# A change to a kernel

A Trainium2 kernel in raw Bass. Each change is traced through the code before it is run; then its result is given, and at the end why.

## The inputs

The reference program's inputs, by name, type and shape:

~~~text
x: float32 [16, 64, 256]
ctx_2048: float32 [16, 64, 256]
mask_BxS2_bk0: bool [16, 64]
g_xattn: float32 [2]
g_ffn: float32 [2]
L0_xattn_w: float32 [256]
L0_xattn_u: float32 [256]
L0_ffn_w_gate_up: float32 [2048, 256]
L0_ffn_w_proj: float32 [256, 1024]
L1_ffn_weight: float32 [256, 256]
L1_ffn_weight_scale: float32 []
L1_ffn_bias: float32 [256]
~~~

## The kernel

This version passes the check below. Parts that the changes do not touch are left out, as marked.

~~~python
from contextlib import ExitStack
import concourse.bass as bass
from concourse import mybir
from concourse.alu_op_type import AluOpType as ALU
ACT = mybir.ActivationFunctionType
AX_X = mybir.AxisListType.X
F32 = mybir.dt.float32
BF16 = mybir.dt.bfloat16
FP16 = mybir.dt.float16
U16 = mybir.dt.uint16
U8 = mybir.dt.uint8
P = 128
LN_EPS = 1e-5
RMS_EPS = 2.0 ** -23
GROUP = 64
SCALE_MIN = 1e-8
WARM_UP = 32
WARM_FFN = 8
WARM_TAIL = 8
WARM_LAST = 10
WEIGHT_CAP = 2.0 ** 59
FP8_MAX = 448.0
# ... lines 23 to 25 left out
MASKED = 1e30
def gated_blocks(nc, x, ctx_in, mask, g_xattn, g_ffn, w_decay, u_bonus, w_gate_up, w_proj,
                 w_lin, w_lin_scale, b_lin, out):
    B, T, C = x.shape
    H = w_proj.shape[1]
    NTOK = B * T
    TILES = NTOK // P
    CHUNKS = 2
    TPC = TILES // CHUNKS
    CT = TPC * P
    BPC = B // CHUNKS
    CH = C // P
    HT = H // P
    RG = 4
    PAIRS = 6
    PARTS = [(0, TPC, 2), (TPC, TPC // 2, 4), (TPC + TPC // 2, TPC // 2, 6)]
    GU_PAIRS = 4
    assert (C, T, H, CT) == (256, 64, 1024, 512)
    with ExitStack() as ctx:
        def sb(name, shape, dt=F32):
            return ctx.enter_context(nc.sbuf_tensor(name, shape, dt))
        def sem(name):
            return ctx.enter_context(nc.semaphore(name))
        ps = ctx.enter_context(nc.psum_tensor("ps", [P, 8, 512], F32))
        xs = sb("xs", [P, TILES, C])
# ... lines 51 to 61 left out
        ident = sb("ident", [P, P])
        group_ones = sb("group_ones", [P, P], BF16)
        group_pick = sb("group_pick", [P, 2], BF16)
        ones_col = sb("ones_col", [P, 1])
        minus_half = sb("minus_half", [P, TPC])
        t_row = sb("t_row", [1, CT], BF16)
        w_row = sb("w_row", [1, C])
        ngrow = sb("ngrow", [1, C])
        ngres = sb("ngres", [1, C])
        ngres2 = sb("ngres2", [1, C])
        ngparts = sb("ngparts", [1, 3, C], BF16)
        wcol = sb("wcol", [P, CH])
        ucol = sb("ucol", [P, CH])
        guard = sb("guard", [P, CH])
        decay_in = sb("decay_in", [P, CH])
        decay = sb("decay", [P, CH])
        bonus = sb("bonus", [P, CH])
        gates = sb("gates", [P, 4])
        tg = sb("tg", [P, 4])
        dec = sb("dec", [P, CH, CT])
        GR = sb("GR", [P, 2, CHUNKS * CH, BPC, T])
        Gs, R = GR[:, 0, :, :, :], GR[:, 1, :, :, :]
        GV = sb("GV", [P, CHUNKS * CH, BPC, T])
        SV = sb("SV", [P, CHUNKS * CH, CT])
# ... lines 86 to 98 left out
        pexp = sb("pexp", [P, 1])
        pscale = sb("pscale", [P, 1])
        rms_eps = sb("rms_eps", [P, 1])
        sil = sb("sil", [P, 2, CT])
        hbuf = sb("hbuf", [P, 2, CT])
        sq = sb("sq", [P, 2, CT])
        sqsum = sb("sqsum", [P, CHUNKS, CT])
        msq = sb("msq", [P, CHUNKS, TPC])
        rinv = sb("rinv", [P, CHUNKS, TPC])
        rcoef = sb("rcoef", [P, CHUNKS, TPC])
        mask_u8 = sb("mask_u8", [P, TILES, T], U8)
        mask_f = sb("mask_f", [P, TILES, T])
        mask_add = sb("mask_add", [P, TILES, T])
        valid = sb("valid", [P, TILES])
        sc = sb("sc", [P, TILES, T])
        scs = sb("scs", [P, TILES, T])
        smax = sb("smax", [P, TILES])
        ssum = sb("ssum", [P, TILES])
        sinv = sb("sinv", [P, TILES])
        scoef = sb("scoef", [P, TILES])
        E = sb("E", [P, TILES, P])
        bias_bc = sb("bias_bc", [P, C])
        bias_g = sb("bias_g", [P, C])
        wls = sb("wls", [P, 1])
        wls_tg = sb("wls_tg", [P, 1])
        wl = sb("wl", [P, CH, C])
        wl_parts = sb("wl_parts", [P, 3, CH, C], BF16)
        amax = sb("amax", [P, len(PARTS)])
        amax1 = sb("amax1", [P, 1])
# ... lines 128 to 133 left out
        ET = wp_raw[:, 0, :]
# ... lines 135 to 138 left out
        squares = [sq[:, 0, :], sq[:, 1, :], S1[:, 1, :], S1[:, 3, :]]
        num = GV
        y = SV
        xn3T = den.rearrange("p (a b) t -> p a (b t)", a=CH)
        xq = wabs[:, 0:2, :]
        res = xs
        in_x = [sem("in_x0"), sem("in_x1")]
        in_ctx = [sem("in_ctx0"), sem("in_ctx1")]
        in_wgu = [sem(f"in_wgu{i}") for i in range(RG)]
        in_wp = sem("in_wp")
        in_wlin = sem("in_wlin")
        in_cols = sem("in_cols")
        in_gates = sem("in_gates")
        in_wls = sem("in_wls")
        in_mask = sem("in_mask")
        in_bias = sem("in_bias")
        ident_0 = sem("ident_0")
        ident_ready = sem("ident_ready")
        const_ready = sem("const_ready")
        group_0 = sem("group_0")
        group_ready = sem("group_ready")
        edges_ready = sem("edges_ready")
# ... lines 161 to 164 left out
        tg_ready = sem("tg_ready")
# ... lines 166 to 233 left out
        bias_ready = sem("bias_ready")
# ... lines 235 to 244 left out
        x_t = x.rearrange("b t c -> (b t) c").rearrange("(i p) c -> p i c", p=P)
        ctx_t = ctx_in.rearrange("b t c -> (b t) c").rearrange("(i p) c -> p i c", p=P)
        out_t = out.rearrange("b t c -> (b t) c").rearrange("(i p) c -> p i c", p=P)
        wgu_t = w_gate_up.rearrange("(g r p) c -> g p r c", g=RG, p=P)
        wp_t = w_proj.rearrange("(d p) h -> p d h", p=P)
        wlin_t = w_lin.rearrange("(o p) i -> p o i", p=P)
        mask_t = mask.rearrange("(i two) m -> two i m", two=2)
        ROW_GROUPS = [0, 2, 1, 3]
        def act_scales(p):
            return p + 1 if p == 0 else p
        LAST_ORDER = (0, 1, 3, 2)
        def by_half(a):
            return a.rearrange("p (c t) -> p c t", c=CH)
        def xqt_block(k):
            return by_half(xqt[:, k, :])
        def xqm_block(k):
            return by_half(xqm[:, k, :])
        def xq_block(k):
            return xq[:, :, 2 * k * P:2 * (k + 1) * P]
        block = ctx.enter_context(nc.Block())
        @block.sync
        def _(sp):
            for h in range(CHUNKS):
                sp.dma_start(xs[:, h * TPC:(h + 1) * TPC, :], x_t[:, h * TPC:(h + 1) * TPC, :]).then_inc(in_x[h], 16)
                if h == 0:
                    sp.dma_start(w_row[:, :], w_decay.rearrange("(a c) -> a c", a=1)).then_inc(in_cols, 16)
                    with nc.allow_non_contiguous_dma(reason="256 channel values onto the partitions"):
                        sp.dma_start(wcol[:, :], w_decay.rearrange("(c p) -> p c", p=P)).then_inc(in_cols, 16)
                        sp.dma_start(ucol[:, :], u_bonus.rearrange("(c p) -> p c", p=P)).then_inc(in_cols, 16)
                sp.dma_start(ctx_sb[:, h * TPC:(h + 1) * TPC, :], ctx_t[:, h * TPC:(h + 1) * TPC, :]).then_inc(in_ctx[h], 16)
                g = ROW_GROUPS[h]
                sp.dma_start(wgu_raw[:, g, :, :], wgu_t[g]).then_inc(in_wgu[g], 16)
            for g in ROW_GROUPS[2:]:
                sp.dma_start(wgu_raw[:, g, :, :], wgu_t[g]).then_inc(in_wgu[g], 16)
            sp.dma_start(wp_raw[:, :, :], wp_t).then_inc(in_wp, 16)
            sp.dma_start(wlin_raw[:, :, :], wlin_t).then_inc(in_wlin, 16)
            sp.dma_start(bias_bc[:, :], b_lin.partition_broadcast(P)).then_inc(in_bias, 16)
            for s in range(2):
                sp.dma_start(mask_u8[64 * s:64 * s + 64, :, :], mask_t[s].partition_broadcast(64)).then_inc(in_mask, 16)
            for k in range(4):
                sp.wait_ge(fin_ready, k + 1)
                sp.dma_start(out_t[:, 2 * k:2 * k + 2, :], res[:, 2 * k:2 * k + 2, :]).then_inc(out_done, 16)
            sp.wait_ge(out_done, 64)
        @block.gpsimd
        def _(pool):
            own = [0]
            def link(ins):
                own[0] += 1
                ins.then_inc(own_p, 1)
                pool.wait_ge(own_p, own[0])
            pool.memset(ident[:, :], 0.0).then_inc(ident_0, 1)
            pool.wait_ge(ident_0, 1)
            pool.affine_select(out=ident[:, :], in_=ident[:, :], compare_op=ALU.not_equal, fill=1.0, base=0,
                               pattern=[[-1, P]], channel_multiplier=1).then_inc(ident_ready, 1)
            pool.memset(minus_half[:, :], -0.5)
            pool.iota(t_row[:, :], pattern=[[0, BPC], [1, T]], base=0, channel_multiplier=0,
                      allow_small_or_imprecise_dtypes=True)
            pool.memset(ones_col[:, :], 1.0).then_inc(const_ready, 1)
            pool.memset(Gs[:, :, :, 0:1], 0.0)
            pool.memset(GV[:, :, :, 0:1], 0.0)
            pool.memset(R[:, :, :, 0:1], 1.0).then_inc(edges_ready, 1)
            pool.memset(dec[:, :, :], 1.0).then_inc(dec_0, 1)
            pool.wait_ge(dec_0, 1)
            pool.memset(dec.rearrange("p c (b t) -> p c b t", t=T)[:, :, :, 0:1], 0.0).then_inc(dec_0, 1)
            def power_and_shift(stage, first, n, count):
                tiles = slice(first, first + n)
                pool.wait_ge(mv_ready[stage], count)
                link(pool.tensor_scalar(ve[:, stage, tiles], mv[:, stage, tiles, 1], LN_EPS, 1.0, ALU.add, ALU.mult))
                link(pool.tensor_tensor(rstd[:, stage, tiles], ve[:, stage, tiles], minus_half[:, 0:n], ALU.pow))
                link(pool.tensor_scalar(nmean[:, tiles], mv[:, stage, tiles, 0], -1.0, 0.0, ALU.mult, ALU.add))
                pool.tensor_tensor(shift[:, tiles], nmean[:, tiles], rstd[:, stage, tiles],
                                   ALU.mult).then_inc(rstd_ready[stage], 1)
            def power(stage, first, n, count):
                tiles = slice(first, first + n)
                pool.wait_ge(mv_ready[stage], count)
                link(pool.tensor_scalar(ve[:, stage, tiles], mv[:, stage, tiles, 1], LN_EPS, 1.0, ALU.add, ALU.mult))
                pool.tensor_tensor(rstd[:, stage, tiles], ve[:, stage, tiles], minus_half[:, 0:n],
                                   ALU.pow).then_inc(rstd_ready[stage], 1)
            def wkv_products(k):
                h, c = k // CH, k % CH
                v = ctxT[:, c, h * CT:(h + 1) * CT].rearrange("p (b t) -> p b t", t=T)
                pool.wait_ge(ctxT_ready, k + 1)
                pool.wait_ge(G_ready, k + 1)
                pool.tensor_tensor(GV[:, k, :, 1:T], Gs[:, k, :, 1:T], v[:, :, 0:T - 1], ALU.mult).then_inc(GV_ready, 1)
            def wkv_out(k):
                pool.wait_ge(Rv_ready, k + 1)
                pool.tensor_tensor(num[:, k, :, :], num[:, k, :, :], SV[:, k, :].rearrange("p (b t) -> p b t", t=T),
                                   ALU.add).then_inc(num_ready, 1)
                pool.wait_ge(num_ready, k + 1)
                pool.wait_ge(inv_ready, k + 1)
                pool.tensor_tensor(y[:, k, :], num[:, k, :, :].rearrange("p b t -> p (b t)"), den[:, k, :],
                                   ALU.mult).then_inc(y_ready, 1)
# ... lines 337 to 339 left out
            for c in range(CH):
                pool.tensor_scalar(dec[:, c, :], dec[:, c, :], decay[:, c:c + 1], 0.0, ALU.mult,
                                   ALU.add).then_inc(dec_ready, 1)
            pool.memset(E[:, :, :], 0.0)
            power(0, TPC, TPC, 2)
            wkv_products(0)
            wkv_products(1)
            wkv_out(0)
            wkv_out(1)
            wkv_products(2)
            wkv_products(3)
            pool.wait_ge(in_mask, 32)
            link(pool.tensor_scalar(mask_f[:, :, :], mask_u8[:, :, :], 1.0, 0.0, ALU.mult, ALU.add))
            pool.tensor_scalar(mask_add[:, :, :], mask_f[:, :, :], -1.0, MASKED, ALU.add, ALU.mult).then_inc(const_ready, 1)
            power_and_shift(1, 0, TPC, 1)
            pool.wait_ge(in_wls, 16)
            pool.wait_ge(tg_ready, 1)
            pool.tensor_tensor(wls_tg[:, :], wls[:, :], tg[:, 3:4], ALU.mult).then_inc(wls_ready, 1)
            pool.wait_ge(gmax_ready, 1)
            pool.partition_all_reduce(gmax_all[:, :], gmax[:, :], P, bass.bass_isa.ReduceOp.max).then_inc(gmax_done, 1)
            pool.wait_ge(in_bias, 16)
            pool.tensor_scalar(bias_g[:, :], bias_bc[:, :], tg[:, 3:4], 0.0, ALU.mult, ALU.add).then_inc(bias_ready, 1)
            def weight_part(n):
                if n == 0:
                    pool.wait_ge(wl_f, 1)
                    ins = pool.tensor_scalar(wl_parts[:, 0, :, :], wl[:, :, :], 1.0, 0.0, ALU.mult, ALU.add)
                elif n == 1:
                    ins = pool.tensor_tensor(wl_res[:, 0, :, :], wl[:, :, :], wl_parts[:, 0, :, :], ALU.subtract)
                elif n == 2:
                    ins = pool.tensor_scalar(wl_parts[:, 1, :, :], wl_res[:, 0, :, :], 1.0, 0.0, ALU.mult, ALU.add)
                else:
                    ins = pool.tensor_tensor(wl_parts[:, 2, :, :], wl_res[:, 0, :, :], wl_parts[:, 1, :, :], ALU.subtract)
                ins.then_inc(wl_ready, 1)
            def sum_squares(h):
                for j in range(HT):
                    pool.wait_ge(sq_ready, h * HT + j + 1)
                    if j == 0:
                        pool.tensor_scalar(sqsum[:, h, :], squares[0], 1.0, 0.0, ALU.mult, ALU.add).then_inc(sqsum_ready, 1)
                    else:
                        pool.wait_ge(sqsum_ready, h * HT + j)
                        pool.tensor_tensor(sqsum[:, h, :], sqsum[:, h, :], squares[j % 4], ALU.add).then_inc(sqsum_ready, 1)
                    if h == 0 and j == 1:
                        wkv_out(2)
# ... lines 383 to 393 left out
            def rms_power(h):
                pool.wait_ge(msq_ready, h + 1)
                pool.tensor_tensor(rinv[:, h, :], msq[:, h, :], minus_half[:, :], ALU.pow).then_inc(rinv_ready, 1)
            def part_power(stage, q):
                power(stage, PARTS[q][0], PARTS[q][1], q + 1)
# ... lines 399 to 406 left out
            pool.wait_ge(amax_ready, 1)
            pool.partition_all_reduce(amax_all[:, :], amax1[:, :], P, bass.bass_isa.ReduceOp.max).then_inc(amax_done, 1)
            pool.wait_ge(xqf_ready, 1)
            pool.wait_ge(xqm_ready, 1)
            pool.tensor_tensor(xqt_block(3), xqt_block(3), xqm_block(3), ALU.add).then_inc(xqs_ready, 1)
            pool.wait_ge(xqs_ready, 1)
            pool.tensor_tensor(xq_block(3), xqt_block(3), xqm_block(3), ALU.subtract).then_inc(xq_ready[1], 1)
        @block.scalar
        def _(act):
            act.dma_start(gates[:, 0:2], g_xattn.partition_broadcast(P)).then_inc(in_gates, 16)
            act.dma_start(gates[:, 2:4], g_ffn.partition_broadcast(P)).then_inc(in_gates, 16)
            act.dma_start(wls[:, :], w_lin_scale.partition_broadcast(P)).then_inc(in_wls, 16)
            act.wait_ge(in_gates, 32)
            act.activation(tg[:, :], gates[:, :], ACT.Tanh).then_inc(tg_ready, 1)
            act.preload_act_table_set("natural_log_exp_and_others")
            act.wait_ge(cols_ready, 1)
            act.activation(decay[:, :], decay_in[:, :], ACT.Exp).then_inc(decay_exp, 1)
            def front_values(h):
                for c in range(CH):
                    act.wait_ge(vT_ready, CH * h + c + 1)
                    act.activation(ctxT[:, c, h * CT:(h + 1) * CT], ps[:, 2 + c, :], ACT.Copy).then_inc(ctxT_ready, 1)
            def front_keys(h):
                if h == 0:
                    act.wait_ge(edges_ready, 1)
                for c in range(CH):
                    k = CH * h + c
                    kps = ps[:, c, :].rearrange("p (b t) -> p b t", t=T)
                    act.wait_ge(kT_ready, k + 1)
                    act.activation(Gs[:, k, :, 1:T], kps[:, :, 0:T - 1], ACT.Exp).then_inc(G_ready, 1)
                    act.activation(R[:, k, :, 1:T], kps[:, :, 1:T], ACT.Exp, bias=bonus[:, c:c + 1]).then_inc(R_ready, 1)
            def invert(k):
                act.wait_ge(den_ready, k + 1)
                act.activation(den[:, k, :], den[:, k, :], ACT.Ln).then_inc(ln_den, 1)
                act.wait_ge(ln_den, k + 1)
                act.activation(den[:, k, :], den[:, k, :], ACT.Exp, scale=-1.0).then_inc(inv_ready, 1)
            def ln_apply(stage, first, n, count):
                act.wait_ge(rstd_ready[stage], count)
                for i in range(first, first + n):
                    ins = act.activation(xn[:, i, :], res[:, i, :], ACT.Identity, scale=rstd[:, stage, i:i + 1],
                                         bias=shift[:, i:i + 1])
                ins.then_inc(xn_ready_act, 1)
            def weights_in(p):
                act.wait_ge(wT_ps, p + 1)
                act.activation(wT[:, p, :], ps[:, 4:6, :].rearrange("p a b -> p (a b)"), ACT.Copy).then_inc(wT_ready, 1)
            def scales_in(p):
                act.wait_ge(wsum_ps, p + 1)
                act.activation(wscale[:, p, :], ps[:, 6:8, :].rearrange("p a b -> p (a b)"), ACT.Copy,
                               scale=1.0 / GROUP).then_inc(wsc_raw, 1)
            def xn_high(h):
                for c in range(CH):
                    act.wait_ge(xnT_ps, CH * h + c + 1)
                    act.activation(xhi[:, h, c, :], ps[:, 2 + c, :], ACT.Copy).then_inc(xhi_ready, 1)
# ... lines 459 to 480 left out
            def ffn_front(n):
                b = n % 2
                act.wait_ge(gate_ps, n + 1)
                if n >= 2:
                    act.wait_ge(h_ready, n - 1)
                act.activation(sil[:, b, :], ps[:, 4 + 2 * b, :], ACT.Silu).then_inc(sil_ready, 1)
            def ffn_back(n):
                h, j, b = n // HT, n % HT, n % 2
                act.wait_ge(h_ready, n + 1)
                act.activation(hhi[:, h, j, :], hbuf[:, b, :], ACT.Copy).then_inc(hhi_ready, 1)
                if n >= 4:
                    act.wait_ge(sqsum_ready, n - 3)
                act.activation(squares[n % 4], hbuf[:, b, :], ACT.Square).then_inc(sq_ready, 1)
            def columns(q):
                first, n, bank = PARTS[q]
                return slice(first * P, (first + n) * P), n * P, bank
            def linear_weight():
                act.wait_ge(wlT_ps, 1)
                act.wait_ge(wls_ready, 1)
                act.activation(wl[:, :, :].rearrange("p c o -> p (c o)"), ps[:, 3, :], ACT.Copy,
                               scale=wls_tg[:, 0:1]).then_inc(wl_f, 1)
            def q_in(q):
                cols, n, bank = columns(q)
                for c in range(CH):
                    act.wait_ge(qT_ps, CH * q + c + 1)
                    act.activation(qT[:, c, cols], ps[:, bank + c, 0:n], ACT.Copy).then_inc(qT_ready, 1)
# ... lines 507 to 520 left out
            def softmax_exp(h):
                act.wait_ge(scs_ready, h + 1)
                for s in range(2):
                    r = slice(64 * s, 64 * s + 64)
                    act.activation(E[r, h * TPC:(h + 1) * TPC, 64 * s:64 * s + 64], scs[r, h * TPC:(h + 1) * TPC, :],
                                   ACT.Exp).then_inc(E_ready, 1)
            def attn_in(q):
                cols, n, bank = columns(q)
                act.wait_ge(ET_ps, q + 1)
                act.activation(ET[:, cols], ps[:, bank + 1, 0:n], ACT.Copy).then_inc(ET_ready, 1)
            def xn3_in(q):
                cols, n, bank = columns(q)
                for c in range(CH):
                    act.wait_ge(xn3T_ps, CH * q + c + 1)
                    act.activation(xn3T[:, c, cols], ps[:, bank + c, 0:n], ACT.Copy).then_inc(xn3T_ready, 1)
# ... lines 536 to 548 left out
            def over_scale(out, k, done):
                act.activation(out, xn3T[:, :, 2 * k * P:2 * (k + 1) * P], ACT.Copy,
                               scale=finv[:, 0:1]).then_inc(done, 1)
            for n, k in enumerate(LAST_ORDER):
                over_scale(by_half(xqe[:, k, :]), k, xqb_ready)
                if k == 3:
                    over_scale(xqt_block(3), 3, xqf_ready)
            for k in range(4):
                act.wait_ge(lin_ps, k + 1)
                act.activation(res[:, 2 * k:2 * k + 2, :].rearrange("p i c -> p (i c)"), ps[:, k, :], ACT.Copy).then_inc(fin_ready, 1)
        @block.tensor
        def _(pe):
            def front_values(h):
                pe.wait_ge(in_ctx[h], 16)
                for c in range(CH):
                    if h > 0:
                        pe.wait_ge(ctxT_ready, CH * (h - 1) + c + 1)
                    for i in range(TPC):
                        t = pe.transpose(ps[:, 2 + c, i * P:(i + 1) * P],
                                         ctx_sb[:, h * TPC + i, c * P:(c + 1) * P], ident[:, :])
                    t.then_inc(vT_ready, 1)
            def front_keys(h):
                pe.wait_ge(xn_ready[0], h + 1)
                if h == 0:
                    pe.wait_ge(guard_rows, 5)
                    pe.wait_ge(const_ready, 1)
                for c in range(CH):
                    if h > 0:
                        pe.wait_ge(R_ready, CH * (h - 1) + c + 1)
                    for i in range(TPC):
                        pe.matmul(ps[:, c, i * P:(i + 1) * P], xn[:, h * TPC + i, c * P:(c + 1) * P], ident[:, :],
                                  start=(i == 0), stop=False, skip_group_check=True)
                    for part in range(3):
                        mm = pe.matmul(ps[:, c, :], ngparts[0:1, part, c * P:(c + 1) * P], t_row[0:1, :],
                                       start=False, stop=(part == 2), skip_group_check=True)
                    mm.then_inc(kT_ready, 1)
            def weight_transposes(p):
                if p < GU_PAIRS:
                    g = ROW_GROUPS[p]
                    pe.wait_ge(in_wgu[g], 16)
                else:
                    pe.wait_ge(in_wp, 16)
                if p > 0:
                    pe.wait_ge(wT_ready, p)
                for a in range(2):
                    for i in range(4):
                        if p < GU_PAIRS:
                            src = wgu_raw[:, g, i, a * P:(a + 1) * P]
                        else:
                            ht = 4 * (p - GU_PAIRS) + 2 * a + i // 2
                            src = wp_raw[:, i % 2, ht * P:(ht + 1) * P]
                        t = pe.transpose(ps[:, 4 + a, i * P:(i + 1) * P], src, ident[:, :])
                t.then_inc(wT_ps, 1)
            def weight_sums(p):
                pe.wait_ge(wabs_ready, p + 1)
                if p == 2:
                    pe.wait_ge(wsc_ready, 2)
                elif p > 0:
                    pe.wait_ge(wsc_raw, act_scales(p - 1))
                for a in range(2):
                    mm = pe.matmul(ps[:, 6 + a, :], group_ones[:, :], wabs[:, p, a * 512:(a + 1) * 512],
                                   start=True, stop=True)
                mm.then_inc(wsum_ps, 1)
            def scale_picks():
                pe.wait_ge(wsc_ready, GU_PAIRS)
                pe.wait_ge(wT_ready, PAIRS)
                for p in range(GU_PAIRS):
                    for q in range(8):
                        n = 2 * (8 * (2 * (p % 2) + p // 2) + q)
                        mm = pe.matmul(ps[:, 5, n:n + 2], wscale[:, p, q * P:(q + 1) * P], group_pick[:, :],
                                       start=True, stop=True)
                mm.then_inc(gmax_ps, 1)
            def y_back(h):
                bank = 2
# ... lines 623 to 686 left out
            def square_sums(h):
                bank = (2, 4)[h]
                pe.wait_ge(sqsum_ready, HT * (h + 1))
                for i in range(TPC):
                    mm = pe.matmul(ps[:, bank, i:i + 1], sqsum[:, h, i * P:(i + 1) * P], ones_col[:, :],
                                   start=True, stop=True)
                mm.then_inc(msq_ps, 1)
# ... lines 694 to 704 left out
            def probs_back(q):
                first, n, bank = PARTS[q]
                pe.wait_ge(E_ready, 2 if q == 0 else 4)
                for i in range(n):
                    t = pe.transpose(ps[:, bank + 1, i * P:(i + 1) * P], E[:, first + i, :], ident[:, :])
                t.then_inc(ET_ps, 1)
            def attend(q):
                first, n, bank = PARTS[q]
                pe.wait_ge(sc_read, 1 if q == 0 else 2)
                pe.wait_ge(ET_ready, q + 1)
                for i in range(n):
                    o = (i % 2) * C
                    mm = pe.matmul(ps[:, bank + i // 2, o:o + C], ET[:, (first + i) * P:(first + i + 1) * P],
                                   ctx_sb[:, first + i, :], start=True, stop=True)
                mm.then_inc(att_ps, 1)
            def linear_weight():
                pe.wait_ge(in_wlin, 16)
                for c in range(CH):
                    for o in range(2):
                        t = pe.transpose(ps[:, 3, c * C + o * P:c * C + (o + 1) * P],
                                         wlin_raw[:, o, c * P:(c + 1) * P], ident[:, :])
                t.then_inc(wlT_ps, 1)
            def residual_back(k):
                for i in range(2):
                    pe.matmul(ps[:, k, i * C:(i + 1) * C], ident[:, :], bias_g[:, :], start=(i == 0), stop=False,
                              skip_group_check=True)
                for i in range(2):
                    pe.matmul(ps[:, k, i * C:(i + 1) * C], ident[:, :], res[:, 2 * k + i, :], start=False, stop=False,
                              skip_group_check=True)
            def keep_warm(n, bank, data):
                for _ in range(n):
                    pe.matmul(ps[:, bank, :], group_ones[:, :], data[:, 0, 0:512], start=True, stop=True)
            pe.wait_ge(ident_ready, 1)
            for _ in range(WARM_UP):
                pe.transpose(ps[:, 7, 0:P], ident[:, :], ident[:, :])
            front_values(0)
            weight_transposes(0)
            front_keys(0)
            pe.wait_ge(group_ready, 1)
            weight_transposes(1)
            weight_sums(0)
            front_values(1)
# ... lines 747 to 828 left out
            for k in range(4):
                pe.wait_ge(xq_ready[k == 3], 1 if k == 3 else k + 1)
                for i in range(2):
                    n = 2 * k + i
                    for c in range(CH):
                        for part in range(3):
                            mm = pe.matmul(ps[:, k, i * C:(i + 1) * C], xq[:, c, n * P:(n + 1) * P],
                                           wl_parts[:, part, c, :], start=False, stop=(c == CH - 1 and part == 2),
                                           skip_group_check=True)
                mm.then_inc(lin_ps, 1)
        @block.vector
        def _(dve):
            own = [0]
            def step(ins):
                own[0] += 1
                ins.then_inc(own_v, 1)
                return own[0]
            def after(count):
                dve.wait_ge(own_v, count)
            flat = "p b t -> p (b t)"
            def ln_stats(stage, first, n):
                last = None
                for i in range(first, first + n):
                    now = step(dve.bn_stats(stats[:, i, :], res[:, i, :]))
                    if i > first:
                        after(last)
                        step(dve.bn_aggr(mv[:, stage, i - 1, :], stats[:, i - 1, :]))
                    last = now
                after(last)
                dve.bn_aggr(mv[:, stage, first + n - 1, :], stats[:, first + n - 1, :]).then_inc(mv_ready[stage], 1)
            def ln_apply(stage, first, n, count):
                dve.wait_ge(mv_ready[stage], count)
                dve.wait_ge(rstd_ready[stage], count)
                for i in range(first, first + n):
                    ins = dve.tensor_scalar(xn[:, i, :], res[:, i, :], mv[:, stage, i, 0:1], rstd[:, stage, i:i + 1],
                                            ALU.subtract, ALU.mult)
                ins.then_inc(xn_ready[stage], 1)
            def wkv_weights(k):
                c = k % CH
                dve.wait_ge(G_ready, k + 1)
                if k < CH:
                    dve.wait_ge(dec_ready, c + 1)
                return step(dve.tensor_tensor_scan(S1[:, k, :], dec[:, c, :], Gs[:, k, :, :].rearrange(flat), 0.0,
                                                   ALU.mult, ALU.add))
            def wkv_denominator(k, s1):
                after(s1)
                dve.wait_ge(R_ready, k + 1)
                dve.scalar_tensor_tensor(out=den[:, k, :], in0=R[:, k, :, :].rearrange(flat), scalar=WEIGHT_CAP,
                                         in1=S1[:, k, :], op0=ALU.min, op1=ALU.add).then_inc(den_ready, 1)
# ... lines 878 to 887 left out
            def wkv(k):
                wkv_denominator(k, wkv_weights(k))
                wkv_values(k)
            def residual(stage, first, n, bank, coef, count):
                for i in range(n):
                    o = (i % 2) * C
                    ins = dve.scalar_tensor_tensor(out=res[:, first + i, :], in0=ps[:, bank + i // 2, o:o + C],
                                                   scalar=coef(first + i), in1=res[:, first + i, :],
                                                   op0=ALU.mult, op1=ALU.add)
                ins.then_inc(res_ready[stage], 1)
                dve.wait_ge(res_ready[stage], count)
            def mix_out(h):
                dve.wait_ge(tg_ready, 1)
                dve.wait_ge(yT_ready, 2 * h + 2)
                residual(1, h * TPC, TPC, 2, lambda i: tg[:, 0:1], h + 1)
            def weights_abs(p):
                dve.wait_ge(wT_ready, p + 1)
                dve.tensor_scalar(wabs[:, p, :].bitcast(U16), wT[:, p, :].bitcast(U16), 0x7FFF, None,
                                  ALU.bitwise_and).then_inc(wabs_ready, 1)
            def weights_clip(p):
                dve.wait_ge(wsc_raw, act_scales(p))
                dve.tensor_scalar(wscale[:, p, :], wscale[:, p, :], SCALE_MIN, None, ALU.max).then_inc(wsc_ready, 1)
            def weights_scale(p):
                dve.wait_ge(wsum_ps, p + 1)
                dve.tensor_scalar(wscale[:, p, :], ps[:, 6:8, :].rearrange("p a b -> p (a b)"), 1.0 / GROUP, SCALE_MIN,
                                  ALU.mult, ALU.max).then_inc(wsc_ready, 1)
            def quant_sign(p):
                b = p % 2
                dve.wait_ge(wmag_ready, p + 1)
                dve.tensor_scalar(wsign[:, b, :].bitcast(U16), wT[:, p, :].bitcast(U16), 0x8000, None,
                                  ALU.bitwise_and).then_inc(wsign_ready, 1)
                dve.wait_ge(wsign_ready, p + 1)
                dve.tensor_tensor(wT[:, p, :].bitcast(U16), wmask[:, b, :].bitcast(U16), wsign[:, b, :].bitcast(U16),
                                  ALU.bitwise_or).then_inc(wq_ready, 1)
            def quant_here_0(p):
                b = p % 2
                dve.wait_ge(wsc_ready, p + 1)
                dve.wait_ge(wsum_ps, p + 1)
                if p >= 2:
                    dve.wait_ge(wq_ready, p - 1)
                after(step(dve.tensor_tensor(wmask[:, b, :], wscale[:, p, :], wabs[:, p, :], ALU.subtract)))
                dve.tensor_tensor(wsign[:, b, :], wmask[:, b, :], wabs[:, p, :], ALU.is_lt).then_inc(own_mask, 1)
            def quant_here_1(p):
                b = p % 2
                dve.wait_ge(own_mask, p + 1)
                after(step(dve.tensor_tensor(wmask[:, b, :], wabs[:, p, :], wmask[:, b, :], ALU.add)))
                dve.tensor_tensor(wmask[:, b, :], wmask[:, b, :], wsign[:, b, :], ALU.mult).then_inc(wmag_ready, 1)
            def quant_here(p):
                quant_here_0(p)
                quant_here_1(p)
            def xn_low(h):
                for c in range(CH):
                    dve.wait_ge(xhi_ready, CH * h + c + 1)
                    dve.tensor_tensor(xlo[:, h, c, :], ps[:, 2 + c, :], xhi[:, h, c, :], ALU.subtract).then_inc(xlo_ready, 1)
# ... lines 942 to 950 left out
            def ffn_low(n):
                h, j, b = n // HT, n % HT, n % 2
                dve.wait_ge(hhi_ready, n + 1)
                dve.tensor_tensor(hlo[:, h, j, :], hbuf[:, b, :], hhi[:, h, j, :], ALU.subtract).then_inc(hlo_ready, 1)
            def mean_square(h):
                dve.wait_ge(msq_ps, h + 1)
                dve.tensor_scalar(msq[:, h, :], ps[:, (2, 4)[h], 0:TPC], 1.0 / H, rms_eps[:, 0:1], ALU.mult,
                                  ALU.add).then_inc(msq_ready, 1)
            def ffn_coef(h):
                dve.wait_ge(rinv_ready, h + 1)
                after(step(dve.tensor_scalar(rcoef[:, h, :], rinv[:, h, :], tg[:, 2:3], None, ALU.mult)))
            def ffn_out(q):
                first, n, _ = PARTS[q]
                dve.wait_ge(proj_ps, 1 + (q > 0))
                residual(2, first, n, (first % TPC) // 2, lambda i: rcoef[:, i // TPC, i % TPC:i % TPC + 1], q + 1)
# ... lines 966 to 981 left out
            def softmax_out(h):
                tiles = slice(h * TPC, (h + 1) * TPC)
                dve.wait_ge(E_ready, 2 * (h + 1))
                after(step(dve.tensor_reduce(ssum[:, tiles], E[:, tiles, :], AX_X, ALU.add)))
                after(step(dve.reciprocal(sinv[:, tiles], ssum[:, tiles])))
                after(step(dve.scalar_tensor_tensor(out=scoef[:, tiles], in0=sinv[:, tiles], scalar=tg[:, 1:2],
                                                    in1=valid[:, tiles], op0=ALU.mult, op1=ALU.mult)))
            def attn_out(q):
                first, n, bank = PARTS[q]
                dve.wait_ge(att_ps, q + 1)
                residual(3, first, n, bank, lambda i: scoef[:, i:i + 1], q + 1)
            def part_stats(stage, q):
                ln_stats(stage, PARTS[q][0], PARTS[q][1])
            def part_apply(stage, q):
                ln_apply(stage, PARTS[q][0], PARTS[q][1], q + 1)
# ... lines 997 to 1011 left out
            def gate_up_bound():
                dve.wait_ge(gmax_ps, 1)
                dve.tensor_reduce(gmax[:, :], ps[:, 5, 0:64].rearrange("p (g n) -> p g n", g=2), AX_X,
                                  ALU.max).then_inc(gmax_ready, 1)
            def power_of_two():
                dve.wait_ge(gmax_done, 1)
                after(step(dve.tensor_tensor(prod[:, :], gmax_all[:, 0:1], gmax_all[:, 1:2], ALU.mult)))
                after(step(dve.tensor_scalar(pexp[:, :].bitcast(mybir.dt.uint32), prod[:, :].bitcast(mybir.dt.uint32),
                                             0x7F800000, None, ALU.bitwise_and)))
                after(step(dve.reciprocal(prod[:, :], pexp[:, :])))
                after(step(dve.tensor_scalar(pscale[:, :], prod[:, :], 0.25, None, ALU.mult)))
                dve.tensor_scalar(rms_eps[:, :], pscale[:, :], pscale[:, 0:1], RMS_EPS, ALU.mult, ALU.mult)
            dve.wait_ge(in_x[0], 16)
            ln_stats(0, 0, TPC)
            dve.wait_ge(in_cols, 48)
            n1 = step(dve.tensor_scalar(guard[:, :], wcol[:, :], 0.0, None, ALU.max))
            dve.tensor_scalar(decay_in[:, :], wcol[:, :], 0.0, None, ALU.min).then_inc(cols_ready, 1)
            dve.tensor_scalar(ngrow[:, :], w_row[:, :], -1.0, 0.0, ALU.mult, ALU.min).then_inc(guard_rows, 1)
            dve.wait_ge(guard_rows, 1)
            dve.tensor_copy(ngparts[:, 0, :], ngrow[:, :]).then_inc(guard_rows, 1)
            after(n1)
            dve.tensor_tensor(bonus[:, :], ucol[:, :], guard[:, :], ALU.add)
            dve.wait_ge(guard_rows, 2)
            dve.tensor_tensor(ngres[:, :], ngrow[:, :], ngparts[:, 0, :], ALU.subtract).then_inc(guard_rows, 1)
            dve.wait_ge(guard_rows, 3)
            dve.tensor_copy(ngparts[:, 1, :], ngres[:, :]).then_inc(guard_rows, 1)
            dve.wait_ge(guard_rows, 4)
            dve.tensor_tensor(ngparts[:, 2, :], ngres[:, :], ngparts[:, 1, :], ALU.subtract).then_inc(guard_rows, 1)
            ln_apply(0, 0, TPC, 1)
            dve.wait_ge(in_x[1], 16)
            ln_stats(0, TPC, TPC)
            weights_abs(0)
            ln_apply(0, TPC, TPC, 2)
            wkv(0)
            weights_abs(1)
            weights_clip(0)
# ... lines 1048 to 1070 left out
            for n in range(CHUNKS * HT):
# ... lines 1072 to 1088 left out
                if n == 5:
                    ln_apply(1, TPC + TPC // 2, TPC // 2, 2)
                    quant_here(5)
                    quant_sign(5)
                if n == 7:
                    xn_low(1)
                if n == HT:
                    dve.wait_ge(const_ready, 2)
                    dve.tensor_reduce(valid[:, :], mask_f[:, :, :], AX_X, ALU.max)
                if n == HT + 1:
                    mean_square(0)
                if n == HT + 2:
                    ffn_coef(0)
                    ffn_out(0)
                if n == HT + 3:
# ... lines 1104 to 1137 left out
            def exponent(k):
                dve.wait_ge(xqb_ready, LAST_ORDER.index(k) + 1)
                return step(dve.tensor_scalar(xqe[:, k, :].bitcast(U16), xqe[:, k, :].bitcast(U16), 0x7F80, None,
                                              ALU.bitwise_and))
            def rounder(k, e):
                after(e)
                return dve.tensor_scalar(xqm[:, k, :], xqe[:, k, :], FP8_LEAST_NORMAL, FP8_MAGIC, ALU.max, ALU.mult)
            def shifted(k, m):
                after(m)
                dve.scalar_tensor_tensor(out=xqt_block(k), in0=xn3T[:, :, 2 * k * P:2 * (k + 1) * P],
                                         scalar=finv[:, 0:1], in1=xqm_block(k), op0=ALU.mult,
                                         op1=ALU.add).then_inc(xqt_ready, 1)
            def rounded(k):
                dve.wait_ge(xqt_ready, k + 1)
                dve.tensor_tensor(xq_block(k), xqt_block(k), xqm_block(k), ALU.subtract).then_inc(xq_ready[0], 1)
# ... lines 1153 to 1164 left out
_INS = ['x', 'ctx_2048', 'mask_BxS2_bk0', 'g_xattn', 'g_ffn', 'L0_xattn_w', 'L0_xattn_u', 'L0_ffn_w_gate_up',
        'L0_ffn_w_proj', 'L1_ffn_weight', 'L1_ffn_weight_scale', 'L1_ffn_bias']
_OUTS = [((16, 64, 256), 'float32')]
def kernel(**inputs):
# ... lines 1169 to 1174 left out
    for name in _INS:
# ... lines 1176 to 1179 left out
        args.append(nc.dram_tensor(f"in_{name}_dram", a.shape, _mybir.dt.from_np(a.dtype), kind="ExternalInput").ap())
    for i, (shape, dtype) in enumerate(_OUTS):
        dt = _mybir.dt.from_np(_np.dtype(dtype))
        args.append(nc.dram_tensor(f"out_{i}_dram", shape, dt, kind="ExternalOutput").ap())
# ... lines 1184 to 1188 left out
~~~

## The check

Each version is built for the chip and then run in the instruction-level simulator with its race detector on. The run must end, and the outputs must be finite and agree with the reference within bounds. A version can fail by a data race, a semaphore race, a deadlock, NaN or inf, wrong values, a read of memory that it has not written, or a refusal by the build. The simulator fills memory that was never written with NaN and refuses most reads of bytes that still belong to an earlier tile.

## Change 1, to the kernel above

~~~diff
--- before.py
+++ after.py
@@ -68,15 +68,21 @@
         w_row = sb("w_row", [1, C])
         ngrow = sb("ngrow", [1, C])
         ngres = sb("ngres", [1, C])
-        ngres2 = sb("ngres2", [1, C])
         ngparts = sb("ngparts", [1, 3, C], BF16)
-        wcol = sb("wcol", [P, CH])
-        ucol = sb("ucol", [P, CH])
+        u_row = sb("u_row", [1, C])
+        b_row = sb("b_row", [1, C])
+        bg_row = sb("bg_row", [1, C])
+        g_row = sb("g_row", [1, 8])
+        ones_row = sb("ones_row", [1, P])
+        ones_row_b = sb("ones_row_b", [1, T], BF16)
+        masked_bias = sb("masked_bias", [P, 1])
+        wcol, ucol = ps[:, 6, 0:CH], ps[:, 6, CH:2 * CH]
+        gate_cols, wls_col = ps[:, 6, 4:8], ps[:, 6, 8:9]
+        mask_ps = ps[:, 7, :]
         guard = sb("guard", [P, CH])
         decay_in = sb("decay_in", [P, CH])
         decay = sb("decay", [P, CH])
         bonus = sb("bonus", [P, CH])
-        gates = sb("gates", [P, 4])
         tg = sb("tg", [P, 4])
         dec = sb("dec", [P, CH, CT])
         GR = sb("GR", [P, 2, CHUNKS * CH, BPC, T])
@@ -102,12 +108,12 @@
         sil = sb("sil", [P, 2, CT])
         hbuf = sb("hbuf", [P, 2, CT])
         sq = sb("sq", [P, 2, CT])
+        m_row = sil[0:1, 0, 0:CT // 2].bitcast(U8).rearrange("a (i s m) -> a i s m", i=TILES, s=2)
+        mb_row = hbuf[0:1, 0, :].bitcast(BF16).rearrange("a (i s m) -> a i s m", i=TILES, s=2)
         sqsum = sb("sqsum", [P, CHUNKS, CT])
         msq = sb("msq", [P, CHUNKS, TPC])
         rinv = sb("rinv", [P, CHUNKS, TPC])
         rcoef = sb("rcoef", [P, CHUNKS, TPC])
-        mask_u8 = sb("mask_u8", [P, TILES, T], U8)
-        mask_f = sb("mask_f", [P, TILES, T])
         mask_add = sb("mask_add", [P, TILES, T])
         valid = sb("valid", [P, TILES])
         sc = sb("sc", [P, TILES, T])
@@ -117,8 +123,6 @@
         sinv = sb("sinv", [P, TILES])
         scoef = sb("scoef", [P, TILES])
         E = sb("E", [P, TILES, P])
-        bias_bc = sb("bias_bc", [P, C])
-        bias_g = sb("bias_g", [P, C])
         wls = sb("wls", [P, 1])
         wls_tg = sb("wls_tg", [P, 1])
         wl = sb("wl", [P, CH, C])
@@ -142,16 +146,17 @@
         xn3T = den.rearrange("p (a b) t -> p a (b t)", a=CH)
         xq = wabs[:, 0:2, :]
         res = xs
-        in_x = [sem("in_x0"), sem("in_x1")]
+        in_x = [sem(f"in_x{i}") for i in range(3)]
         in_ctx = [sem("in_ctx0"), sem("in_ctx1")]
         in_wgu = [sem(f"in_wgu{i}") for i in range(RG)]
         in_wp = sem("in_wp")
         in_wlin = sem("in_wlin")
-        in_cols = sem("in_cols")
-        in_gates = sem("in_gates")
-        in_wls = sem("in_wls")
+        in_rows = sem("in_rows")
         in_mask = sem("in_mask")
-        in_bias = sem("in_bias")
+        mask_row = sem("mask_row")
+        mask_ps_ready = sem("mask_ps_ready")
+        mask_ready = sem("mask_ready")
+        cols_ps = sem("cols_ps")
         ident_0 = sem("ident_0")
         ident_ready = sem("ident_ready")
         const_ready = sem("const_ready")
@@ -248,7 +253,7 @@
         wgu_t = w_gate_up.rearrange("(g r p) c -> g p r c", g=RG, p=P)
         wp_t = w_proj.rearrange("(d p) h -> p d h", p=P)
         wlin_t = w_lin.rearrange("(o p) i -> p o i", p=P)
-        mask_t = mask.rearrange("(i two) m -> two i m", two=2)
+        mask_t = mask.rearrange("(a i two) m -> a i two m", a=1, two=2)
         ROW_GROUPS = [0, 2, 1, 3]
         def act_scales(p):
             return p + 1 if p == 0 else p
@@ -265,12 +270,11 @@
         @block.sync
         def _(sp):
             for h in range(CHUNKS):
-                sp.dma_start(xs[:, h * TPC:(h + 1) * TPC, :], x_t[:, h * TPC:(h + 1) * TPC, :]).then_inc(in_x[h], 16)
                 if h == 0:
-                    sp.dma_start(w_row[:, :], w_decay.rearrange("(a c) -> a c", a=1)).then_inc(in_cols, 16)
-                    with nc.allow_non_contiguous_dma(reason="256 channel values onto the partitions"):
-                        sp.dma_start(wcol[:, :], w_decay.rearrange("(c p) -> p c", p=P)).then_inc(in_cols, 16)
-                        sp.dma_start(ucol[:, :], u_bonus.rearrange("(c p) -> p c", p=P)).then_inc(in_cols, 16)
+                    for q in range(2):
+                        sp.dma_start(xs[:, 2 * q:2 * q + 2, :], x_t[:, 2 * q:2 * q + 2, :]).then_inc(in_x[q], 16)
+                else:
+                    sp.dma_start(xs[:, TPC:TILES, :], x_t[:, TPC:TILES, :]).then_inc(in_x[2], 16)
                 sp.dma_start(ctx_sb[:, h * TPC:(h + 1) * TPC, :], ctx_t[:, h * TPC:(h + 1) * TPC, :]).then_inc(in_ctx[h], 16)
                 g = ROW_GROUPS[h]
                 sp.dma_start(wgu_raw[:, g, :, :], wgu_t[g]).then_inc(in_wgu[g], 16)
@@ -278,9 +282,6 @@
                 sp.dma_start(wgu_raw[:, g, :, :], wgu_t[g]).then_inc(in_wgu[g], 16)
             sp.dma_start(wp_raw[:, :, :], wp_t).then_inc(in_wp, 16)
             sp.dma_start(wlin_raw[:, :, :], wlin_t).then_inc(in_wlin, 16)
-            sp.dma_start(bias_bc[:, :], b_lin.partition_broadcast(P)).then_inc(in_bias, 16)
-            for s in range(2):
-                sp.dma_start(mask_u8[64 * s:64 * s + 64, :, :], mask_t[s].partition_broadcast(64)).then_inc(in_mask, 16)
             for k in range(4):
                 sp.wait_ge(fin_ready, k + 1)
                 sp.dma_start(out_t[:, 2 * k:2 * k + 2, :], res[:, 2 * k:2 * k + 2, :]).then_inc(out_done, 16)
@@ -297,9 +298,14 @@
             pool.affine_select(out=ident[:, :], in_=ident[:, :], compare_op=ALU.not_equal, fill=1.0, base=0,
                                pattern=[[-1, P]], channel_multiplier=1).then_inc(ident_ready, 1)
             pool.memset(minus_half[:, :], -0.5)
+            pool.memset(masked_bias[:, :], -MASKED)
+            pool.memset(ones_row[:, :], 1.0)
+            pool.memset(ones_row_b[:, :], 1.0)
             pool.iota(t_row[:, :], pattern=[[0, BPC], [1, T]], base=0, channel_multiplier=0,
                       allow_small_or_imprecise_dtypes=True)
             pool.memset(ones_col[:, :], 1.0).then_inc(const_ready, 1)
+            pool.wait_ge(in_mask, 16)
+            pool.tensor_scalar(mb_row[:, :, :, :], m_row[:, :, :, :], 1.0, 0.0, ALU.mult, ALU.add).then_inc(mask_row, 1)
             pool.memset(Gs[:, :, :, 0:1], 0.0)
             pool.memset(GV[:, :, :, 0:1], 0.0)
             pool.memset(R[:, :, :, 0:1], 1.0).then_inc(edges_ready, 1)
@@ -348,17 +354,12 @@
             wkv_out(1)
             wkv_products(2)
             wkv_products(3)
-            pool.wait_ge(in_mask, 32)
-            link(pool.tensor_scalar(mask_f[:, :, :], mask_u8[:, :, :], 1.0, 0.0, ALU.mult, ALU.add))
-            pool.tensor_scalar(mask_add[:, :, :], mask_f[:, :, :], -1.0, MASKED, ALU.add, ALU.mult).then_inc(const_ready, 1)
             power_and_shift(1, 0, TPC, 1)
-            pool.wait_ge(in_wls, 16)
             pool.wait_ge(tg_ready, 1)
             pool.tensor_tensor(wls_tg[:, :], wls[:, :], tg[:, 3:4], ALU.mult).then_inc(wls_ready, 1)
             pool.wait_ge(gmax_ready, 1)
             pool.partition_all_reduce(gmax_all[:, :], gmax[:, :], P, bass.bass_isa.ReduceOp.max).then_inc(gmax_done, 1)
-            pool.wait_ge(in_bias, 16)
-            pool.tensor_scalar(bias_g[:, :], bias_bc[:, :], tg[:, 3:4], 0.0, ALU.mult, ALU.add).then_inc(bias_ready, 1)
+            pool.tensor_scalar(bg_row[:, :], b_row[:, :], tg[0:1, 3:4], 0.0, ALU.mult, ALU.add).then_inc(bias_ready, 1)
             def weight_part(n):
                 if n == 0:
                     pool.wait_ge(wl_f, 1)
@@ -413,11 +414,20 @@
             pool.tensor_tensor(xq_block(3), xqt_block(3), xqm_block(3), ALU.subtract).then_inc(xq_ready[1], 1)
         @block.scalar
         def _(act):
-            act.dma_start(gates[:, 0:2], g_xattn.partition_broadcast(P)).then_inc(in_gates, 16)
-            act.dma_start(gates[:, 2:4], g_ffn.partition_broadcast(P)).then_inc(in_gates, 16)
-            act.dma_start(wls[:, :], w_lin_scale.partition_broadcast(P)).then_inc(in_wls, 16)
-            act.wait_ge(in_gates, 32)
-            act.activation(tg[:, :], gates[:, :], ACT.Tanh).then_inc(tg_ready, 1)
+            act.dma_start(w_row[:, :], w_decay.rearrange("(a c) -> a c", a=1)).then_inc(in_rows, 16)
+            act.dma_start(u_row[:, :], u_bonus.rearrange("(a c) -> a c", a=1)).then_inc(in_rows, 16)
+            act.dma_start(g_row[:, 0:2], g_xattn.rearrange("(a c) -> a c", a=1)).then_inc(in_rows, 16)
+            act.dma_start(g_row[:, 2:4], g_ffn.rearrange("(a c) -> a c", a=1)).then_inc(in_rows, 16)
+            act.dma_start(g_row[:, 4:5], w_lin_scale.rearrange("(a c) -> a c", a=1)).then_inc(in_rows, 16)
+            act.dma_start(b_row[:, :], b_lin.rearrange("(a c) -> a c", a=1)).then_inc(in_rows, 16)
+            act.dma_start(m_row[:, :, :, :], mask_t).then_inc(in_mask, 16)
+            act.wait_ge(cols_ps, 1)
+            act.activation(wls[:, :], wls_col, ACT.Copy)
+            act.activation(tg[:, :], gate_cols, ACT.Tanh).then_inc(tg_ready, 1)
+            act.wait_ge(const_ready, 1)
+            act.wait_ge(mask_ps_ready, 1)
+            act.activation(mask_add.rearrange("p i m -> p (i m)"), mask_ps, ACT.Identity, scale=MASKED,
+                           bias=masked_bias[:, 0:1]).then_inc(mask_ready, 1)
             act.preload_act_table_set("natural_log_exp_and_others")
             act.wait_ge(cols_ready, 1)
             act.activation(decay[:, :], decay_in[:, :], ACT.Exp).then_inc(decay_exp, 1)
@@ -558,6 +568,18 @@
                 act.activation(res[:, 2 * k:2 * k + 2, :].rearrange("p i c -> p (i c)"), ps[:, k, :], ACT.Copy).then_inc(fin_ready, 1)
         @block.tensor
         def _(pe):
+            def spread_rows():
+                pe.wait_ge(const_ready, 1)
+                pe.wait_ge(in_rows, 96)
+                for c in range(CH):
+                    pe.matmul(wcol[:, c:c + 1], w_row[0:1, c * P:(c + 1) * P], ones_row[0:1, 0:1], start=True, stop=True)
+                    pe.matmul(ucol[:, c:c + 1], u_row[0:1, c * P:(c + 1) * P], ones_row[0:1, 0:1], start=True, stop=True)
+                pe.matmul(ps[:, 6, 4:9], ones_row[0:1, :], g_row[0:1, 0:5], start=True, stop=True).then_inc(cols_ps, 1)
+                pe.wait_ge(mask_row, 1)
+                for half in range(2):
+                    mm = pe.matmul(ps[64 * half:64 * half + 64, 7, :], ones_row_b[0:1, :], mb_row[0:1, :, half, :],
+                                   start=True, stop=True)
+                mm.then_inc(mask_ps_ready, 1)
             def front_values(h):
                 pe.wait_ge(in_ctx[h], 16)
                 for c in range(CH):
@@ -601,6 +623,9 @@
                 t.then_inc(wT_ps, 1)
             def weight_sums(p):
                 pe.wait_ge(wabs_ready, p + 1)
+                if p == 0:
+                    pe.wait_ge(tg_ready, 1)
+                    pe.wait_ge(mask_ready, 1)
                 if p == 2:
                     pe.wait_ge(wsc_ready, 2)
                 elif p > 0:
@@ -726,7 +751,7 @@
                 t.then_inc(wlT_ps, 1)
             def residual_back(k):
                 for i in range(2):
-                    pe.matmul(ps[:, k, i * C:(i + 1) * C], ident[:, :], bias_g[:, :], start=(i == 0), stop=False,
+                    pe.matmul(ps[:, k, i * C:(i + 1) * C], ones_row[0:1, :], bg_row[0:1, :], start=(i == 0), stop=False,
                               skip_group_check=True)
                 for i in range(2):
                     pe.matmul(ps[:, k, i * C:(i + 1) * C], ident[:, :], res[:, 2 * k + i, :], start=False, stop=False,
@@ -737,6 +762,7 @@
             pe.wait_ge(ident_ready, 1)
             for _ in range(WARM_UP):
                 pe.transpose(ps[:, 7, 0:P], ident[:, :], ident[:, :])
+            spread_rows()
             front_values(0)
             weight_transposes(0)
             front_keys(0)
@@ -849,6 +875,8 @@
             def ln_stats(stage, first, n):
                 last = None
                 for i in range(first, first + n):
+                    if stage == 0 and i % 2 == 0 and i <= TPC:
+                        dve.wait_ge(in_x[i // 2], 16)
                     now = step(dve.bn_stats(stats[:, i, :], res[:, i, :]))
                     if i > first:
                         after(last)
@@ -1021,9 +1049,10 @@
                 after(step(dve.reciprocal(prod[:, :], pexp[:, :])))
                 after(step(dve.tensor_scalar(pscale[:, :], prod[:, :], 0.25, None, ALU.mult)))
                 dve.tensor_scalar(rms_eps[:, :], pscale[:, :], pscale[:, 0:1], RMS_EPS, ALU.mult, ALU.mult)
-            dve.wait_ge(in_x[0], 16)
+            dve.wait_ge(mask_ps_ready, 1)
+            dve.tensor_reduce(valid[:, :], mask_ps.rearrange("p (i m) -> p i m", m=T), AX_X, ALU.max)
             ln_stats(0, 0, TPC)
-            dve.wait_ge(in_cols, 48)
+            dve.wait_ge(cols_ps, 1)
             n1 = step(dve.tensor_scalar(guard[:, :], wcol[:, :], 0.0, None, ALU.max))
             dve.tensor_scalar(decay_in[:, :], wcol[:, :], 0.0, None, ALU.min).then_inc(cols_ready, 1)
             dve.tensor_scalar(ngrow[:, :], w_row[:, :], -1.0, 0.0, ALU.mult, ALU.min).then_inc(guard_rows, 1)
@@ -1038,7 +1067,6 @@
             dve.wait_ge(guard_rows, 4)
             dve.tensor_tensor(ngparts[:, 2, :], ngres[:, :], ngparts[:, 1, :], ALU.subtract).then_inc(guard_rows, 1)
             ln_apply(0, 0, TPC, 1)
-            dve.wait_ge(in_x[1], 16)
             ln_stats(0, TPC, TPC)
             weights_abs(0)
             ln_apply(0, TPC, TPC, 2)
@@ -1092,9 +1120,6 @@
                     quant_sign(5)
                 if n == 7:
                     xn_low(1)
-                if n == HT:
-                    dve.wait_ge(const_ready, 2)
-                    dve.tensor_reduce(valid[:, :], mask_f[:, :, :], AX_X, ALU.max)
                 if n == HT + 1:
                     mean_square(0)
                 if n == HT + 2:
~~~

### Trace

1. The diff in order.
- Tensors: drops `ngres2`, SBUF `wcol`, `ucol`, `gates`, `mask_u8`, `mask_f`, `bias_bc`, `bias_g`. Adds one-partition rows and `masked_bias`. `wcol`, `ucol`, `gate_cols`, `wls_col` become columns of bank 6, and `mask_ps` is bank 7. `m_row` aliases `sil`, `mb_row` aliases `hbuf`.
- Semaphores: three `in_x`; `in_rows`, `mask_row`, `mask_ps_ready`, `mask_ready`, `cols_ps`.
- SP: x half 0 goes in two DMAs; the small loads leave.
- Pool: new memsets and the cast to `mb_row`; the late mask work and two waits go; `bg_row` is new.
- ACT: seven row DMAs, `wls`, `tg`, `mask_add` from PSUM.
- PE: `spread_rows`, two waits in `weight_sums(0)`, K=1 bias matmuls.
- DVE: `in_x` waits move into `ln_stats`; `valid` is computed first.

2. Row DMA counts. `w_row`, `u_row`, two `g_row` pairs, `g_row[:, 4:5]` and `b_row` make six DMAs, 6*16 = 96. `pe.wait_ge(in_rows, 96)` needs the full total, so no partial mixture of completions can meet it. `in_mask` has one DMA and a wait of 16. The `g_row` matmul reads 0:5, all five loaded; elements 5:8 are never read.

3. Sizes. TILES = 1024/128 = 8. `m_row` has 256 fp32 = 1024 bytes = 8*2*64 uint8. `mb_row` has 512 fp32 = 2048 bytes = 1024 bf16. Each mask matmul takes [1,64] stationary and 8*64 = 512 moving elements into one full bank of 512 fp32. The halves start at partitions 0 and 64, both multiples of 32. Column matmuls write 0:2, 2:4 and 4:9 of bank 6 without overlap.

4. Does `start=True` repeated in bank 6 damage earlier columns? The Trainium skill's PSUM page says the flag clears bits over the bank, not data. No group there accumulates later, so each product stays.

5. Start-up cycle? Pool raises `const_ready` to 1 before `pool.wait_ge(in_mask, 16)`. ACT issues the mask DMA before its first wait. PE gets `ident_ready` and `const_ready`, then 96, and raises `cols_ps`; Pool raises `mask_row`; PE raises `mask_ps_ready`. DVE's `mask_ps_ready` wait and ACT's third are then met. None of these producers waits for DVE or for a later ACT item. `weight_sums(0)` waits on `tg_ready` and `mask_ready`, both before any ACT wait on `cols_ready`. No cycle appears.

6. Pool memset cover. `masked_bias`, `ones_row` and `ones_row_b` precede `ones_col` with its increment, and PE and ACT wait for `const_ready` 1. Pool cores may run apart, but the engine queue is strict FIFO and the increment requires all eight cores to be done with the last memset; each core takes its shares in order. `act.wait_ge(const_ready, 1)` closes the bias read.

7. Aliases. Could `sil` be overwritten while Pool reads `m_row`? ACT's first printed `sil` write is in `ffn_front`, after `act.wait_ge(mask_ps_ready, 1)`; that increment follows PE's `mask_row` wait, hence Pool's cast. `hbuf` is read by PE until `mask_ps_ready`, and DVE waits on that first. `ffn_mul` is partly left out, but any DVE write is behind that wait.

8. Moved reads. `ngrow` on DVE reads `w_row` after `cols_ps`, which follows 96. Pool's `wls_tg` needs ACT's `wls`: that Copy sits before `tg` in a strict FIFO, and Pool waits `tg_ready` 1. `b_row` is covered by the same chain through `cols_ps`. `bias_ready` is still raised once; the PE wait for it lies in left-out lines.

9. Banks 6 and 7 are rewritten by `weight_sums(0)`. ACT's reads end before `tg_ready` and `mask_ready`. DVE's reads of `wcol`, `ucol` and `mask_ps` all precede `weights_abs(0)` in its FIFO, and PE waits `wabs_ready` 1. The earlier warm-up transposes in bank 7 are on PE's own ordered queue. `front_values` uses banks 2, 3, `weight_transposes` banks 4, 5, `front_keys` banks 0, 1. No writer reaches the columns early.

10. Two readers. ACT's `mask_add` and DVE's `valid` both become ready at `mask_ps_ready` 1 and read bank 7; bank 6 can also be read by both after `cols_ps`. Nothing orders them. The PSUM page warns that on silicon even read against read in one bank and quadrant raises a collision and can return wrong data. That is a real chip hazard. Whether the simulator's detector counts two reads is not shown; no byte is changed by either, so a conflict of values does not exist. This stays open as a risk.

11. Engine legality. Pool touches no PSUM operand in the new lines. `bonus` takes `ucol` from PSUM and `guard` from SBUF, one PSUM input. The other new DVE and ACT reads have one fp32 PSUM input. Matmul outputs are PSUM, operands SBUF starting at partition 0, with dtype pairs fp32/fp32 and bf16/bf16.

12. Values. Partition 64s+r, tile i receives row `mb_row[:, i, s, :]`, that is mask row 2i+s, as before. For mask 1, 1e30*1 - 1e30 = 0; for 0 it is -1e30, matching the old (m-1)*1e30. `valid` is the max over 64 entries per tile. K=1 products with 1.0 reproduce the columns, and `ones_row` by `bg_row` gives the bias on every partition.

13. Does `mask_add` reach DVE in order? `weights_clip(0)` waits `wsc_raw`, raised by ACT after the mask activation in its FIFO. `softmax_in` is partly left out; the removed `const_ready` 2 wait cannot be matched against it. `const_ready` now stays at 1 in the printed lines, and no printed wait asks for 2.

14. `in_x` waits. `ln_stats(0, 0, 4)` waits at i=0 on index 0 and at i=2 on 1; `ln_stats(0, 4, 4)` waits at i=4 on 2; i=6 is excluded by `i <= TPC`. The third DMA fills tiles 4..7, so every tile is loaded first.

15. Weighing. Write and read orderings, counts and values close. The riskiest new access is the pair of bank 7 reads, ordered against writers by `mask_ps_ready` and `pe.wait_ge(mask_ready, 1)` with `wabs_ready`, but not against each other. A pass is forecast, with a bank conflict as the main alternative.

Verdict before the run: it passes the check (chance of passing: 73 in 100).

### Result

The version failed with a data race.

~~~text
PsumBankConflict: PSUM bank conflict (core 0): Activation READ(ps) and the earlier DVE READ(ps) both use PSUM bank 7, partitions 0-31, and nothing orders them: the earlier instruction is DVE instruction #7 and engine Activation is only synchronized with DVE instructions through #0.
Prior Instruction I-1329 : DVE TensorReduce wait:S[mask_ps_ready]>=1 out=[dt.float32@valid_set:[[8, 128], [1, 8]]] in=[dt.float32@ps_set+3584:[[4096, 128], [64, 8], [1, 64]]] op=AluOpType.max axis=AxisListType.X 
Current Instruction I-266 : ACT Activation wait:S[mask_ps_ready]>=1 out=[dt.float32@mask_add_set:[[512, 128], [1, 512]]] in=[dt.float32@ps_set+3584:[[4096, 128], [1, 512]], dt.float32@masked_bias_set:[[1, 128], [1, 1]], 1000000000000000000000000000000, 0] func=ActivationFunctionType.Identity  update:S[mask_ready]++1
~~~

## Trying a fix

Step 10 found it: DVE's `valid` `TensorReduce`, its instruction #7, and ACT's `mask_add` `Activation` are the message's two reads of bank 7. A repair can order them, and also the bank 6 pairs; `mask_ready`, raised by ACT after all three of its reads, supplies both orders.

~~~diff
--- before.py
+++ after.py
@@ -1051,4 +1051,5 @@
                 dve.tensor_scalar(rms_eps[:, :], pscale[:, :], pscale[:, 0:1], RMS_EPS, ALU.mult, ALU.mult)
             dve.wait_ge(mask_ps_ready, 1)
+            dve.wait_ge(mask_ready, 1)
             dve.tensor_reduce(valid[:, :], mask_ps.rearrange("p (i m) -> p i m", m=T), AX_X, ALU.max)
             ln_stats(0, 0, TPC)
~~~

ACT's reads of `wls_col`, `gate_cols` and `mask_ps` all end before `mask_ready` reaches 1, so DVE's reads of banks 6 and 7 now follow them. ACT needs only `cols_ps`, `const_ready` and `mask_ps_ready` first, none of which waits for DVE, so no cycle arises. `mask_ready` is raised once, and the wait also orders `mask_add` before later DVE work. What remains is a second fault in left-out lines or in the masked values that the race hid. Chance of passing: 85 in 100.

The patched version passed the check.

The run confirms that one added wait removes the reported race and that no further fault stops the check; the patched version was not run on a chip. It cures the fault, at the bank 6 reads too, since ACT's reads of both banks precede `mask_ready`. Given up is the overlap of DVE's first work with those reads. `ln_stats(0, 0, TPC)` also waits now, though it needs neither bank; the `valid` lines could follow it.

## Why change 1 failed

The rule is on the Trainium skill's PSUM page: two engines' accesses to one bank and quadrant must be kept apart in time, reads against reads included, even at different columns. Before the change the mask, the gates and the decay columns lay in SBUF, which has no such bank rule.

A chip is exposed too: the page measured ScalarE read against VectorE read raising `PSUM_COLLISION`, mostly with wrong data, when the two overlap. This kernel on a chip: not run.

The trace in hindsight. Step 10 found the exact pair and wrote "Nothing orders them", then weakened it with "no byte is changed by either, so a conflict of values does not exist". It left open whether the detector counts two reads, although the page that it cited includes them; the run shows that it does.

Step 15 then ranked this unclosed pair below a pass at 73, although it named the missing order again. Step 9 is sound only for writers: `wabs_ready` and `mask_ready` hold PE off banks 6 and 7 and say nothing about the two readers. The second pair in step 10, on bank 6, was also unordered in the failing code, though no run reported it. The counts of steps 2, 3 and 14 hold on recount.

To carry over. When a change moves small operands from SBUF into PSUM, list every PE, ACT and DVE access to each bank and quadrant and find an order, by one semaphore or a chain of them, between each two accesses from different engines, even where both only read or touch different columns; a shared wait on the producer orders neither against the other.
